# A change to a kernel

A Trainium2 kernel in raw Bass. Each change is traced through the code before it is run; then its result is given, and at the end why.

## The inputs

From the reference program:

~~~python
kernel_name = 'mk_xattn_ffn_d2_seqx_r8_c159d5'
~~~

The reference program's inputs, by name, type and shape:

~~~text
x: float32 [32, 64, 512]
ctx_4096: float32 [32, 64, 512]
mask_BxSxS2_ff1: float32 [32, 64, 64]
mask_1x1xSxS2_ff0: float32 [1, 1, 64, 64]
L0_xattn_wq: float32 [512, 4096]
L0_xattn_wk: float32 [512, 1024]
L0_xattn_wv: float32 [512, 1024]
L0_xattn_wo: float32 [4096, 512]
L0_ffn_qweight_gu: uint32 [64, 2752]
L0_ffn_qzeros_gu: uint32 [4, 344]
L0_ffn_scales_gu: float32 [4, 2752]
L0_ffn_g_idx_gu: int32 [512]
L0_ffn_qweight_down: uint32 [172, 512]
L0_ffn_qzeros_down: uint32 [10, 64]
L0_ffn_scales_down: float32 [10, 512]
L0_ffn_g_idx_down: int32 [1376]
L1_xattn_q_proj_w: float32 [4096, 512]
L1_xattn_k_proj_w: float32 [1024, 512]
L1_xattn_v_proj_w: float32 [1024, 512]
L1_xattn_o_proj_w: float32 [512, 4096]
L1_xattn_q_norm_w: float32 [128]
L1_xattn_k_norm_w: float32 [128]
L1_ffn_Wq: float32 [64, 512]
L1_ffn_Wr: float32 [48, 64]
L1_ffn_aux_keys: float32 [128, 64]
L1_ffn_aux_values: float32 [128, 512]
L1_ffn_Wvd: float32 [32, 512]
L1_ffn_Wvu: float32 [512, 32]
L1_ffn_Wu1: float32 [128, 512]
L1_ffn_bu1: float32 [128]
L1_ffn_Wu2: float32 [1, 128]
L1_ffn_bu2: float32 [1]
L1_ffn_gate_w1: float32 []
L1_ffn_gate_bias: float32 []
L1_ffn_log_rel: float32 [128]
~~~

## The kernel

This version passes the check below. Parts that the changes do not touch are left out, as marked.

~~~python
from contextlib import ExitStack
import numpy as np
import concourse.bass as bass
from concourse import mybir
F32 = mybir.dt.float32
F16 = mybir.dt.float16
BF16 = mybir.dt.bfloat16
U32 = mybir.dt.uint32
I32 = mybir.dt.int32
U8 = mybir.dt.uint8
ALU = mybir.AluOpType
ACTF = mybir.ActivationFunctionType
# ... lines 13 to 18 left out
NC = T // TC
BC = TC // SQ
INTER = 1376
NSLOT, BOT, RDIM, VB = 128, 64, 48, 32
LN_EPS = 1e-5
ISQ = float(1.0 / np.sqrt(np.float32(DH)))
# ... lines 25 to 34 left out
UNIT = [{gc: u for u, gc in enumerate(units)} for units in UNITS]
# ... lines 36 to 39 left out
    def of(self, key=None, n=1):
        self.count += n
        self.value[key] = self.count
        return self.handle
# ... lines 44 to 51 left out
        self.do, self.real, self.passed = do, real, {}
    def wait_ge(self, signal, key):
        self.wait_count(signal, signal.value[key] if self.real else 0)
# ... lines 55 to 59 left out
def build(nc, din, out):
    ctx = ExitStack()
    with ctx:
# ... lines 63 to 82 left out
        PB = [ctx.enter_context(nc.psum_tensor(f"PB{i}", [128, 512], F32)) for i in range(8)]
# ... lines 84 to 89 left out
        IDXG, IDXD = CST[:, 256:257], CST[:, 257:258]
        at = [0]
# ... lines 92 to 107 left out
        SS = words(6656, 1024).rearrange("p (a n) -> p a n", a=2)
# ... lines 109 to 131 left out
        OHD, SCD, ZPD = TB[0:64, 0:1376], TB[0:64, 1376:1888], TB[0:10, 1888:2400]
        SCT, ZPT, OHG = TB[0:64, 2400:5152], TB[0:4, 5152:7904], TB[0:64, 7904:8416]
# ... lines 134 to 143 left out
            [b[:, 4096 * c:4096 * c + 4096].bitcast(F32) for c in (2, 3) for b in (XTB, CTB)] + \
            [AR[:, 3072:5120], AR[:, 8704:10752]]
        wpos = [0]
        def tw(rows, n):
            o = wpos[0]
            wpos[0] += n
            assert wpos[0] <= 4096
            return STG[0:rows, o:o + n]
        WQM = tw(128, 256).rearrange("p (k n) -> p k n", k=4)
# ... lines 153 to 164 stand in the diff
                self.ht = x.rearrange("p (k t) -> p k t", k=4)
                self.qy, self.ug = k[:, 0:512], k[:, 512:1024]
                t4 = [v.rearrange("p (t n) -> p t n", t=4)
                      for v in (k[:, 1536:2048], x[:, 0:512], x[:, 512:1024], x[:, 1024:1536])]
                self.a, self.r, self.s, self.r2 = t4
                self.w = x[:, 1536:2048]
        PLACE = [Place(c) for c in range(NC)]
        LNS, LNM, LNV, LNR, LNC, LNN, LNK = sm(24), sm(8), sm(4), sm(4), sm(4), sm(4), sm(4)
        MXT, SMT, RCT, RSQ, HLF = sm(16), sm(16), sm(16), sm(16), sm(16)
# ... lines 174 to 198 left out
        z_mm, gu_mm, y_mm, t_mm, row_mm = [signal(n) for n in ("z_mm", "gu_mm", "y_mm", "t_mm", "row_mm")]
# ... lines 200 to 202 left out
        k_sq, q_sq, tab_hi, uq_hi, silu_ok, h_hi, t_act, x_out, squared = \
# ... lines 204 to 207 left out
        at_lo, x_add, ln_eps, ln_x, xt_lo, uq, hf, tab, k_e, k_ms, kt_lo, q_ms, l1_ok, t_dve, fin = \
# ... lines 209 to 246 left out
        def plan_ln(L, u, i, c, early=True):
            if early:
                plan(L, u - 1, 9, "ln_stats", i, c)
            for half, (norm, turn, low) in enumerate(((0, 2, 3), (3, 5, 6))):
# ... lines 251 to 253 left out
        def plan_at(L, key, *places):
            for (u, slot, *bank), stage in zip(places, (("amax", key), ("peak", key), ("scale", key), ("low", key, 0),
                                                        ("low", key, 1))):
                plan(L, u, slot, *stage, *bank)
# ... lines 258 to 291 left out
        for half in range(2):
# ... lines 293 to 317 left out
        TB_Q, TB_UP = (1, 1, 1), (2, 2, 6)
        TB_R, TB_A, TB_LG, TB_W = (2, 2, 7), (3, 3, 1), (6, 6, 4, 1), (1, 2, 4)
        TB_OUT = {0: (2, 3, 2, 3), 1: (0, 1, 5, 5), 2: (6, 3, 6, 3), 3: (1, 5, 0, 2)}
        RB_UP, RB_Q, RB_RA, RB_W = (1, 4, 1, 4), (3, 5, 3, 5), (0, 2, 0, 2), (7, 4, 7, 4)
# ... lines 322 to 349 left out
        for slot, stage in enumerate((("l1_setup", 0), ("peak", ("l1",), 4), ("scale", ("l1",)), ("l1_setup", 1))):
# ... lines 351 to 384 left out
        before = {x: LN_TILES[n - 2] for n, x in enumerate(LN_TILES) if n > 1}
# ... lines 386 to 401 left out
        def sync(sp):
            xv = din["x"].rearrange("(t p) d -> p t d", p=128)
            ov = out.rearrange("(t p) d -> p t d", p=128)
            sp.do.dma_start(CST[:, :], din["const_f"]).then_inc(cst_in.of("cst", 16), 16)
            sp.do.dma_start(SHC[:, :], din["const_u"]).then_inc(sh_in.of("sh", 16), 16)
            held = {}
            for key, areas in LOADS:
# ... lines 409 to 415 left out
                elif key[0] == "c":
                    c, i = key[1], areas[0]
                    sp.do.dma_start(AREA[i].rearrange("p (k t) -> p k t", k=4),
                                    din["ctxT"].rearrange("(k p) t -> p k t", p=128)[:, :, c * TC:(c + 1) * TC]
                                    ).then_inc(landed[i].of(key, 16), 16)
                elif key[0] == "w":
# ... lines 422 to 426 left out
                    if kind == 0:
                        sp.do.dma_start(s4, din[f"wq{L}"].rearrange("(k p) n -> p k n", p=128)[:, :, g * 512:(g + 1) * 512]
                                        ).then_inc(landed[i].of(key, 16), 16)
                    elif kind == 1:
                        s4 = AREA[i][:, 0:1024].rearrange("p (k n) -> p k n", k=4)
                        for j, nm in enumerate(("wk", "wv")):
                            sp.do.dma_start(s4[:, :, j * 128:(j + 1) * 128],
                                            din[f"{nm}{L}"].rearrange("(k p) n -> p k n", p=128)[:, :, g * 128:(g + 1) * 128]
                                            ).then_inc(landed[i].of(key, 16), 16)
                    else:
                        sp.do.dma_start(s4, din[f"wo{L}"].rearrange("(h p) n -> p h n", p=128)[:, 4 * g:4 * g + 4, :]
                                        ).then_inc(landed[i].of(key, 16), 16)
                elif key[0] == "mask":
                    src = din["mask0"].rearrange("b q k -> q b k")
# ... lines 441 to 443 left out
                elif key[0] == "tables":
                    name, n, wd = (("scales_gu", 4, 2752), ("scales_d", 10, 512))[key[1]]
                    sp.do.dma_start(STG[0:n, 0:wd], din[name]).then_inc(landed[0].of(key, 16), 16)
                    name, n, wd, o = (("qzeros_gu", 4, 344, 2752), ("qzeros_d", 10, 64, 512))[key[1]]
                    sp.do.dma_start(STG[0:n, o:o + wd].bitcast(U32), din[name]).then_inc(landed[0].of(key, 16), 16)
                    name, wd, o = (("gidx_gu", 512, 3096), ("gidx_d", INTER, 576))[key[1]]
                    sp.do.dma_start(STG[0:64, o:o + wd].bitcast(I32), din[name].unsqueeze(0).to_broadcast([64, wd])
                                    ).then_inc(landed[0].of(key, 16), 16)
                    sp.wait_ge(ln_mm, (0, NC - 1, 3))
                    sp.do.dma_start(FLAT[key[1]], din[("flat_gu", "flat_d")[key[1]]]).then_inc(landed[0].of(key, 16), 16)
                elif key[0] == "gu":
                    s, n = key[1], sum(step_tiles(key[1]))
                    q = AREA[0][:, 0:8 * n].rearrange("p (k f) -> p k f", k=4)
                    for k in range(KT):
                        for j in range(2):
                            sp.do.dma_start(q[:, k, j * n:(j + 1) * n].bitcast(U32),
                                            din["qw_gu"][16 * k:16 * k + 16, j * INTER + 256 * s:j * INTER + 256 * s + n]
                                            .unsqueeze(1).to_broadcast([16, 8, n])).then_inc(landed[0].of(key, 16), 16)
                elif key[0] == "dn":
                    s = key[1]
                    q = AREA[1][:, 0:1024].rearrange("p (j f) -> p j f", j=2)
                    for j, wd in enumerate(step_tiles(s)):
                        sp.do.dma_start(q[0:wd, j, :].bitcast(U32),
                                        din["qw_d"][32 * s + 16 * j:32 * s + 16 * j + wd // 8, :]
                                        .unsqueeze(1).to_broadcast([wd // 8, 8, D])).then_inc(landed[1].of(key, 16), 16)
                elif key[0] == "l1":
                    sp.wait_ge(lo_of(w(1, 0, 2)), (w(1, 0, 2), 3))
                    for n, name in enumerate(("qnw", "knw")):
                        sp.do.dma_start(AREA[0][:, 128 * n:128 * n + 128], din[name].to_broadcast([128, 128])
                                        ).then_inc(landed[0].of(key, 16), 16)
                    for half in range(2):
                        sp.do.dma_start(MASK1[64 * half:64 * half + 64, :], din["mask1"]).then_inc(mask1_in.of("mask1", 16), 16)
                else:
                    for dst, src in (
                        (WQM, din["wqm"].rearrange("(k p) n -> p k n", p=128)),
# ... lines 479 to 485 stand in the diff
                        (GWT, din["gate_w1"].to_broadcast([128, 1])),
                        (GBT, din["gate_bias"].to_broadcast([128, 1])),
                    ):
                        sp.do.dma_start(dst, src).then_inc(tail_in.of("tail", 16), 16)
            for c, t in OUT_ORDER:
                sp.wait_ge(*((x_out, (c, t)) if (c, t) in BY_PE else (fin, (c, t))))
                sp.do.dma_start(ov[:, 4 * c + t, :], X[:, 4 * c + t, :]).then_inc(out_done.of("out", 16), 16)
            sp.wait_ge(out_done, "out")
        def tensor(pe):
            emptied = [()] * 8
            def bank(i, *after):
                for sig, key in emptied[i]:
                    pe.wait_ge(sig, key)
                emptied[i] = after
                return PB[i]
# ... lines 501 to 507 left out
            def keys(u):
                g, c = UNITS[0][u]
                wkv = wset_of(0, g)[1]
                b = bank(2, (k_rot, u), (k_cos, u))
# ... lines 512 to 519 left out
            def values(u):
                g, c = UNITS[0][u]
                wkv = wset_of(0, g)[1]
                b = bank(3, (v_hi, (0, u, 0)), (v_lo, (0, u, 0)))
# ... lines 524 to 531 left out
            def keys_values(u, half):
                g, c = UNITS[1][u]
                wkv = wset_of(1, g)[1]
                b = bank(2 + half, (v_lo, (1, u, half)), (k_e, (u, half)))
                weights(1, g, 1)
                context(c)
                for t2 in range(2):
                    tok = slice((2 * half + t2) * 128, (2 * half + t2 + 1) * 128)
                    n = 0
                    for k in range(KT):
                        for x, y in THREE:
                            m = pe.do.matmul(b[:, t2 * 256:(t2 + 1) * 256], CT[x][c][:, k, tok], wkv[y][:, k, :],
# ... lines 544 to 546 left out
            def queries(L, u, h):
                g, c = UNITS[L][u]
                wq = wset_of(L, g)[0]
                b = bank(QB[h], (q_cos, (u, h)) if L == 0 else (q_lo, (1, u, h)))
# ... lines 551 to 561 left out
            def scores(L, u):
# ... lines 563 to 565 left out
                for pair in range(2):
                    by_pe = L == 0 and u in MASK_BY_PE
                    bk = bank(4 + pair, (s_sub if by_pe else s_out, (L, u, pair)))
# ... lines 569 to 575 left out
                    for b in range(BC):
                        for n, (x, y) in enumerate(THREE):
# ... lines 578 to 580 left out
            def turn_p(L, u):
                for pair in range(2):
                    bk = bank(4 + pair, (pt_hi, (L, u, pair)), (pt_lo, (L, u, pair)))
# ... lines 584 to 587 left out
            def output(L, u, t):
# ... lines 589 to 594 left out
                b = bank(WB_OUT[t], (x_add, (L, u, t)))
# ... lines 596 to 602 left out
            def turn_k(u):
                b = bank(4, (kt_hi, (1, u)), (kt_lo, (1, u)))
# ... lines 605 to 608 left out
            def norm_q(u):
                bk = bank(5, (q_ms, u))
# ... lines 611 to 613 left out
                for pair in range(2):
                    for b in range(BC):
                        o = bk[:, pair * BC + b:pair * BC + b + 1]
                        for n, s in enumerate((SQH, SQL)):
                            m = pe.do.matmul(o, rows_of(s, pair, b), ONEB[:, 0:1], start=n == 0, stop=n == 1)
                m.then_inc(qn_mm.of(u), 1)
            def weigh(L, u):
                vd = V[u % 2]
                for j in range(2):
                    bk = [bank(PVB[j][odd], (at_hi, (L, u, j, odd)), (at_lo, (L, u, j, odd))) for odd in range(2)]
# ... lines 624 to 629 left out
                    for jj in range(2):
                        b2 = 2 * j + jj
                        for n, (x, y) in enumerate(THREE):
                            for odd in range(2):
                                rows = slice(64 * odd, 64 * odd + 64)
                                m = pe.do.matmul(bk[odd][:, jj * 256:(jj + 1) * 256], vd[x][rows, b2, :], PT[y][rows, :, b2, :],
                                                 start=n == 0, stop=n == 2)
                    m.then_inc(pv_mm.of((L, u, j)), 1)
            def keep_warm(n, i):
                b = bank(i)
                pe.wait_ge(ones_ok, "id")
                for _ in range(n):
                    pe.do.matmul(b[:, :], IDB[:, :], IDB[:, :].unsqueeze(1).to_broadcast([128, 4, 128]), start=True, stop=True)
            def peak(key, i):
                b = bank(i, (peak_ok, key))
                pe.wait_ge(cst_in, "cst")
                pe.wait_ge(squared if key in BY_SQUARES else amax, key)
                pe.do.matmul(b[:, 0:128], PRP[key][:, 0:1].to_broadcast([128, 128]), IDN, start=True, stop=True
# ... lines 648 to 651 left out
            def ln_turn(i, c, half):
                pe.wait_ge(cst_in, "cst")
                for t, bi in zip((2 * half, 2 * half + 1), ln_banks(i, c, half)):
                    b = bank(bi, (xt_lo, (i, c, t)))
# ... lines 656 to 659 left out
            def unpack(s, k):
                n = sum(step_tiles(s))
                cols = [slice(j * INTER + 256 * s, j * INTER + 256 * s + n) for j in range(2)]
                oh = OHG[:, k * 128:(k + 1) * 128]
                iz, is_ = unpack_banks(s, k)
                bz, bs = bank(iz, (uq, (s, k, "sub"))), bank(is_, (uq, (s, k, "mul")))
                for key in (("sc", 0), ("zp", 0), ("gi", 0)):
                    pe.wait_ge(tab, key)
                for j in range(2):
                    m = pe.do.matmul(bz[:, j * n:(j + 1) * n], oh[0:4, :], ZPT[:, cols[j]], start=True, stop=True)
                m.then_inc(z_mm.of((s, k, "z")), 1)
                for j in range(2):
                    m = pe.do.matmul(bs[:, j * n:(j + 1) * n], oh, SCT[:, cols[j]], start=True, stop=True)
                m.then_inc(z_mm.of((s, k, "s")), 1)
            def unpack_d(s, j):
                wd, f0 = step_tiles(s)[j], 256 * s + 128 * j
                bz, bs = bank(4, (uq, ("d", s, j, "sub"))), bank(5, (uq, ("d", s, j, "mul")))
# ... lines 677 to 682 left out
            def gate_up(s, c, j):
# ... lines 684 to 686 left out
                for half in range(2):
                    b = bank(2 * j + half, (hf, (s, c, j)) if half else (silu_ok, (s, c, j)))
                    cols = slice(half * n + j * 128, half * n + j * 128 + wd)
                    e = 0
                    for k in range(KT):
                        pe.wait_ge(uq_hi, (s, k))
                        pe.wait_ge(uq_lo, (s, k))
                        for x, y in THREE:
                            m = pe.do.matmul(b[0:wd, :], GUW[pl][x][:, k, cols], XT[y][c][:, k, :],
# ... lines 696 to 698 left out
            def down(s, c, t01=(0, 1, 2, 3)):
# ... lines 700 to 705 left out
                for t in t01:
                    b = bank(down_bank(s, t), (x_add, ("f", s, c, t)))
                    e, last = 0, 3 * len(tiles) - 1
                    for j, wd in enumerate(tiles):
# ... lines 710 to 714 left out
            def tail_setup(part):
                if part == 0:
                    pe.wait_ge(tail_in, "tail")
                    b = bank(2, (t_act, "rk"))
                    pe.do.matmul(b[0:48, 0:128], WRT, AKT, start=True, stop=True).then_inc(t_mm.of("rk"), 1)
                    b = bank(3, (t_act, "t1"))
                    for k in range(KT):
                        m = pe.do.matmul(b[0:32, 0:128], WVD[:, k, :], AVT[:, k, :], start=k == 0, stop=k == 3)
                    m.then_inc(t_mm.of("t1"), 1)
                    b = bank(6, (t_act, "wr"))
                    pe.do.transpose(b[0:48, 0:64], WRT, IDN[0:64, 0:64]).then_inc(t_mm.of("wr"), 1)
                else:
                    b = bank(2, (t_act, "av"))
                    pe.wait_ge(t_act, "t1")
                    pe.do.matmul(b[:, :], T1T, WVU, start=True, stop=True).then_inc(t_mm.of("av"), 1)
# ... lines 730 to 736 stand in the diff
                for k in range(KT):
                    m = pe.do.transpose(b[:, k * 128:(k + 1) * 128], LNB[:, t % 2, k * 128:(k + 1) * 128], IDN)
                m.then_inc(ln_mm.of((3, c, t)), 1)
            def t_turn(c, half):
                t_turn_tile(c, 2 * half)
                t_turn_tile(c, 2 * half + 1)
            def t_q(c):
                b = bank(TB_Q[c], (t_act, ("q", c)))
                for t in range(4):
# ... lines 746 to 752 stand in the diff
                for t in range(4):
                    pe.wait_ge(t_act, ("ht", c, t))
                for k in range(KT):
                    m = pe.do.matmul(b[:, :], WU1[:, k, :], PLACE[c].ht[:, k, :], start=k == 0, stop=k == 3)
# ... lines 757 to 774 stand in the diff
                for t in range(4):
                    m = pe.do.matmul(b[:, t:t + 1], PLACE[c].ug[:, t * 128:(t + 1) * 128], WU2[:, 0:1], start=True, stop=True)
                m.then_inc(t_mm.of(("lg", c)), 1)
            def t_turn_w(c):
                p = PLACE[c]
                b = bank(TB_W[c], (t_act, ("w", c)))
                pe.wait_ge(t_act, ("exp", c))
                for t in range(4):
                    m = pe.do.transpose(b[:, t * 128:(t + 1) * 128], p.a[:, t, :], IDN)
                m.then_inc(t_mm.of(("w", c)), 1)
            def t_mean():
                b = bank(6, (t_dve, "mean"))
# ... lines 787 to 789 left out
            def t_out(c, t):
                taken = (t_act, ("res", c, t)) if c < 2 else (fin, (c, t))
                b = bank(TB_OUT[c][t], taken)
                pe.wait_ge(t_act, ("w", c) if c < 3 else ("w", c, t))
                pe.wait_ge(t_act, "av")
                pe.do.matmul(b[:, :], PLACE[c].w[:, t * 128:(t + 1) * 128], AV3, start=True, stop=True
                             ).then_inc(t_mm.of(("out", c, t)), 1)
            def t_sum(c, t):
                b = bank(SUM_BANK[c, t], (x_out, (c, t)))
# ... lines 799 to 802 left out
            def r_up(t):
                b, tok = bank(RB_UP[t], (t_act, ("u", 3, t))), slice(t * 128, (t + 1) * 128)
                pe.wait_ge(t_act, ("ht", 3, t))
                for k in range(KT):
                    m = pe.do.matmul(b[:, 0:128], WU1[:, k, :], PLACE[3].ht[:, k, tok], start=k == 0, stop=k == 3)
                m.then_inc(t_mm.of(("u", 3, t)), 1)
            def r_q(t):
                b, tok = bank(RB_Q[t], (t_act, ("q", 3, t))), slice(t * 128, (t + 1) * 128)
                pe.wait_ge(t_act, ("ht", 3, t))
                for k in range(KT):
                    m = pe.do.matmul(b[0:64, 0:128], WQM[:, k, :], PLACE[3].ht[:, k, tok], start=k == 0, stop=k == 3)
                m.then_inc(t_mm.of(("q", 3, t)), 1)
            def r_ra(t):
                b, tok = bank(RB_RA[t], (t_dve, ("a", 3, t))), slice(t * 128, (t + 1) * 128)
                pe.wait_ge(t_act, ("q", 3, t))
                pe.do.matmul(b[:, 0:128], PLACE[3].qy[0:64, tok], RKW, start=True, stop=True)
                pe.do.matmul(b[:, 128:256], PLACE[3].qy[0:64, tok], AKT, start=True, stop=True
                             ).then_inc(t_mm.of(("ra", 3, t)), 1)
            def r_lg():
                b = bank(TB_LG[3], (t_dve, ("lg", 3)))
                for t in range(4):
                    pe.wait_ge(t_act, ("u", 3, t))
                    m = pe.do.matmul(b[:, t:t + 1], PLACE[3].ug[:, t * 128:(t + 1) * 128], WU2[:, 0:1], start=True, stop=True)
                m.then_inc(t_mm.of(("lg", 3)), 1)
            def r_turn_w(t):
                b = bank(RB_W[t], (t_act, ("w", 3, t)))
                pe.wait_ge(t_act, ("exp", 3, t))
                pe.do.transpose(b[:, 0:128], PLACE[3].a[:, t, :], IDN).then_inc(t_mm.of(("w", 3, t)), 1)
# ... lines 831 to 837 left out
            def front(L, u, beside):
                if L == 0:
                    if u > 1:
                        keys(u)
# ... lines 842 to 998 left out
        def scalar(act):
            copy = ACTF.Copy
# ... lines 1001 to 1009 left out
            def high(key):
# ... lines 1011 to 1024 left out
                dst = wset_of(L, g)[kind][0]
# ... lines 1026 to 1047 left out
            def turned_k(u):
# ... lines 1049 to 1051 left out
                act.do.activation(KR[0:64, :], PB[2][64:128, :], copy).then_inc(k_rot.of((u, 0)), 1)
                act.do.activation(KR[64:128, :], PB[2][0:64, :], copy).then_inc(k_rot.of(u), 1)
# ... lines 1054 to 1059 left out
            def keys_0(u):
# ... lines 1061 to 1063 left out
                act.do.activation(KTT[0], KF, copy).then_inc(kt_hi.of((0, u)), 1)
            def turned_q(u, h):
# ... lines 1066 to 1069 left out
                act.do.activation(rt[0:64, :], b[64:128, :], copy).then_inc(q_rot.of((u, h, 0)), 1)
                act.do.activation(rt[64:128, :], b[0:64, :], copy).then_inc(q_rot.of((u, h)), 1)
            def queries_0(u, h):
# ... lines 1073 to 1075 left out
                act.do.activation(head_of(QT[0], h), by_batch(M1[h]), copy).then_inc(q_hi.of((0, u, h)), 1)
            def values_1(u, half):
# ... lines 1078 to 1081 left out
                act.do.activation(V[u % 2][0][:, 2 * half:2 * half + 2, :], src[:, :, 128:256], copy
# ... lines 1083 to 1093 left out
            def keys_1(u):
# ... lines 1095 to 1097 left out
                act.do.activation(KTT[0], PB[4][:, :], copy).then_inc(kt_hi.of((1, u)), 1)
            def queries_1(u, h):
# ... lines 1100 to 1108 left out
                act.do.activation(head_of(QT[0], h), v3, copy).then_inc(q_hi.of((1, u, h)), 1)
# ... lines 1110 to 1122 left out
            def turned_p(L, u):
                for pair in range(2):
# ... lines 1125 to 1127 left out
                    act.do.activation(PT[0][:, pair, :, :], PB[4 + pair][:, :].rearrange("p (b n) -> p b n", b=4), copy
                                      ).then_inc(pt_hi.of((L, u, pair)), 1)
            def weighed(L, u):
                for j in range(2):
# ... lines 1132 to 1136 left out
                    for odd in range(2):
                        b = PB[PVB[j][odd]]
                        hi = AT[0].rearrange("p h (b o q) -> p b o h q", o=2, q=SQ)[:, 2 * j:2 * j + 2, odd, :, :]
                        act.do.activation(hi, b[:, :].rearrange("p (b h q) -> p b h q", b=2, h=4), copy
# ... lines 1141 to 1149 left out
            def ln_turn(i, c, half):
                for t, bi in zip((2 * half, 2 * half + 1), ln_banks(i, c, half)):
# ... lines 1152 to 1158 left out
                    act.do.activation(XT[0][c][:, :, t * 128:(t + 1) * 128],
                                      PB[bi][:, :].rearrange("p (k t) -> p k t", k=4), copy).then_inc(xt_hi.of((i, c, t)), 1)
# ... lines 1161 to 1163 left out
            def table_scale(kind, part):
                n, wd, dst = ((4, 2752, SCT), (10, 512, SCD))[kind]
                if part == 3:
# ... lines 1167 to 1169 left out
                    act.do.activation(dst[0:n, :], STG[0:n, 0:wd], copy, scale=inverse(key)[0:n, :]).then_inc(tab_hi.of(kind), 1)
            def unpack_hi(s, k):
# ... lines 1172 to 1182 left out
                act.do.activation(GUW[pl][0][:, k, 0:2 * n], q, copy).then_inc(uq_hi.of((s, k)), 1)
            def unpack_d(s, j):
# ... lines 1185 to 1193 left out
                act.do.activation(DW[pl][0][0:wd, j, :], q, copy).then_inc(uq_hi.of(("d", s, j)), 1)
# ... lines 1195 to 1205 left out
            def hidden(s, c, j):
# ... lines 1207 to 1214 left out
                act.do.activation(HB[(4 * s + c) % 2][0][0:wd, j, :], SG[j][0:wd, :], copy).then_inc(h_hi.of((s, c, j)), 1)
            def tail_setup(part):
                if part == 0:
                    act.wait_ge(t_mm, "rk")
                    act.do.activation(RKT, PB[2][0:48, 0:128], copy).then_inc(t_act.of("rk"), 1)
                    act.wait_ge(t_mm, "t1")
                    act.do.activation(T1T, PB[3][0:32, 0:128], copy).then_inc(t_act.of("t1"), 1)
                    act.wait_ge(t_mm, "wr")
                    act.do.activation(WR48, PB[6][0:48, 0:64], copy).then_inc(t_act.of("wr"), 1)
                else:
# ... lines 1225 to 1231 stand in the diff
                act.do.activation(PLACE[c].ht[:, :, t * 128:(t + 1) * 128],
                                  PB[TB_TURN[c][t]][:, :].rearrange("p (k t) -> p k t", k=4), copy
                                  ).then_inc(t_act.of(("ht", c, t)), 1)
            def t_turn(c, half):
                t_turn_tile(c, 2 * half)
                t_turn_tile(c, 2 * half + 1)
# ... lines 1238 to 1244 stand in the diff
            def t_exp(c):
                act.wait_ge(t_dve, ("max", c))
                for t in range(4):
                    n = 4 * c + t
                    act.do.activation(PLACE[c].a[:, t, :], PLACE[c].a[:, t, :], ACTF.Exp, bias=NMX[:, n:n + 1],
                                      accum_out=SUMS[:, n:n + 1]).then_inc(t_act.of(("exp", c)), 1)
            def t_turn_w(c):
                act.wait_ge(t_mm, ("w", c))
                act.do.activation(PLACE[c].w, PB[TB_W[c]][:, :], copy).then_inc(t_act.of(("w", c)), 1)
# ... lines 1254 to 1264 left out
            def t_out(c, t):
                act.wait_ge(t_mm, ("out", c, t))
                act.do.activation(result(c, t), PB[TB_OUT[c][t]][:, :], copy).then_inc(t_act.of(("res", c, t)), 1)
            def t_sum(c, t):
# ... lines 1269 to 1271 left out
                act.do.activation(DIAG[c, t], IDN, copy, scale=GR[:, n:n + 1]).then_inc(t_act.of(("diag", c, t)), 1)
            def t_sum_out(c, t):
                act.wait_ge(t_mm, ("sum", c, t))
                act.do.activation(X[:, 4 * c + t, :], PB[SUM_BANK[c, t]][:, :], copy).then_inc(x_out.of((c, t)), 1)
            def r_up(t):
                tok = slice(t * 128, (t + 1) * 128)
                act.wait_ge(t_mm, ("u", 3, t))
                act.do.activation(PLACE[3].ug[:, tok], PB[RB_UP[t]][:, 0:128], ACTF.Gelu_apprx_tanh, bias=BU1
                                  ).then_inc(t_act.of(("u", 3, t)), 1)
            def r_q(t):
                tok = slice(t * 128, (t + 1) * 128)
                act.wait_ge(t_mm, ("q", 3, t))
                act.wait_ge(v_mm, (1, NU - 1, 1))
                act.do.activation(PLACE[3].qy[0:64, tok], PB[RB_Q[t]][0:64, 0:128], copy).then_inc(t_act.of(("q", 3, t)), 1)
            def r_exp(t):
                act.wait_ge(t_dve, ("max", 3, t))
                act.do.activation(PLACE[3].a[:, t, :], PLACE[3].a[:, t, :], ACTF.Exp, bias=NMX[:, 12 + t:13 + t],
                                  accum_out=SUMS[:, 12 + t:13 + t]).then_inc(t_act.of(("exp", 3, t)), 1)
            def r_turn_w(t):
                tok = slice(t * 128, (t + 1) * 128)
                act.wait_ge(t_mm, ("w", 3, t))
                act.wait_ge(t_mm, ("q", 3, t))
                act.do.activation(PLACE[3].w[:, tok], PB[RB_W[t]][:, 0:128], copy).then_inc(t_act.of(("w", 3, t)), 1)
# ... lines 1295 to 1463 left out
        def vector(dve):
# ... lines 1465 to 1558 left out
            def turned_q(u, h):
# ... lines 1560 to 1562 left out
                dve.do.tensor_tensor(by_batch(M1[h]), by_batch(PB[QB[h]][:, :]),
                                     COST.unsqueeze(1).to_broadcast([128, BC, SQ]), ALU.mult).then_inc(q_cos.of((u, h)), 1)
# ... lines 1565 to 1571 left out
            def values_1(u, half):
# ... lines 1573 to 1578 left out
                dve.do.tensor_tensor(KF.rearrange("p (t d) -> p t d", t=4)[:, tsl, :], src[:, :, 0:128],
                                     WQK.unsqueeze(1).to_broadcast([128, 2, 128]), ALU.mult).then_inc(k_e.of((u, half)), 1)
# ... lines 1581 to 1583 left out
                if half == 1:
                    dve.wait_ge(co_ok, (1, u, 1))
                    dve.do.tensor_scalar(KSS[:, :], KSS[:, :], 1.0 / DH, co(1, u, 1), ALU.mult, ALU.add).then_inc(k_ms.of(u), 1)
# ... lines 1587 to 1593 left out
            def norm_q(u):
# ... lines 1595 to 1598 left out
                dve.do.tensor_scalar(RSQ[:, :], PB[5][:, 0:16], 1.0 / DH, eco(1, g, 0), ALU.mult, ALU.add).then_inc(q_ms.of(u), 1)
# ... lines 1600 to 1629 left out
            def soft_max_1(u):
# ... lines 1631 to 1641 left out
                for pair in range(2):
                    dve.wait_ge(s_out, (1, u, pair))
                    dve.do.scalar_tensor_tensor(v[pair], v[pair], PWN[:, 2:3], MASK1.unsqueeze(1).to_broadcast([128, BC, SQ]),
                                                ALU.mult, ALU.add).then_inc(dv.of(), 1)
# ... lines 1646 to 1655 left out
            def soft_sum(L, u):
                summed = []
                for pair in range(2):
                    cols = slice(pair * BC, (pair + 1) * BC)
                    dve.wait_ge(exp_ok, (L, u, pair))
                    dve.do.tensor_reduce(SMT[:, cols], by_batch(SS[:, pair, :]), AX, ALU.add).then_inc(dv.of(), 1)
                    summed.append(dv.count)
                for pair in range(2):
                    cols = slice(pair * BC, (pair + 1) * BC)
# ... lines 1665 to 1667 left out
                    dve.do.reciprocal(RCT[:, cols], SMT[:, cols]).then_inc(rcp.of((L, u, pair)), 1)
# ... lines 1669 to 1695 left out
            def table_scale(kind, part):
                key = ("sc", kind)
                n, wd, dst = ((4, 2752, SCT), (10, 512, SCD))[kind]
# ... lines 1699 to 1704 left out
                elif part == 4:
                    dve.wait_ge(tab_hi, kind)
                    dve.do.scalar_tensor_tensor(dst[32:32 + n, :], sf, inverse(key)[0:n, :], dst[0:n, :], ALU.mult, ALU.subtract
# ... lines 1708 to 1714 left out
            def table_zeros(kind, part):
                n, wd, o, dst = ((4, 344, 2752, ZPT), (10, 64, 512, ZPD))[kind]
# ... lines 1717 to 1727 left out
                else:
                    table_free(kind)
                    dve.wait_count(dv, dv.count)
                    dve.do.tensor_scalar(dst, uz, 1.0, None, ALU.add).then_inc(tab.of(("zp", kind)), 1)
# ... lines 1732 to 1737 left out
            def table_groups(kind, part):
                n, wd, o, dst, idx = ((4, 512, 3096, OHG, IDXG), (10, INTER, 576, OHD, IDXD))[kind]
                gf = STG[0:64, o:o + wd]
                if part == 0:
                    dve.wait_ge(landed[0], ("tables", kind))
                    dve.do.tensor_scalar(IDXN[0:64, kind:kind + 1], idx[0:64, :], float(n), None, ALU.subtract).then_inc(dv.of(), 1)
                    dve.do.tensor_scalar(gf, gf.bitcast(I32), float(-n), float(n - 1), ALU.max, ALU.min
                                         ).then_inc(tab.of(("clamped", kind)), 1)
                elif part == 1:
                    dve.wait_ge(tab, ("clamped", kind))
                    table_free(kind)
                    dve.do.tensor_scalar(dst, gf, idx[0:64, :], None, ALU.is_equal).then_inc(tab.of(("ahead", kind)), 1)
                else:
                    dve.wait_ge(tab, ("ahead", kind))
                    dve.wait_count(dv, dv.count)
                    dve.do.scalar_tensor_tensor(dst, gf, IDXN[0:64, kind:kind + 1], dst, ALU.is_equal, ALU.add
# ... lines 1754 to 1786 left out
            def down(s, c, t01=(0, 1, 2, 3)):
                dve.wait_ge(tab, ("factors",))
                for t in t01:
# ... lines 1790 to 1792 left out
                    dve.do.scalar_tensor_tensor(xs, PB[down_bank(s, t)][:, :], CY[:, :], xs, ALU.mult, ALU.add
# ... lines 1794 to 1812 left out
            def t_stats_tile(c, t):
# ... lines 1814 to 1819 left out
                small(LNV[:, t:t + 1], LNM[:, 2 * t + 1:2 * t + 2], LN_EPS, None, ALU.add, ALU.bypass, ln_eps, (3, c, t))
# ... lines 1821 to 1827 left out
            def t_norm(c, half):
                t_norm_tile(c, 2 * half)
                t_norm_tile(c, 2 * half + 1)
            def t_var(c):
                v = VAR[:, 4 * c:4 * c + 4]
                for t in range(4):
                    dve.wait_ge(ln_pow, (3, c, t) if c == NC - 1 else (3, c))
                dve.do.tensor_tensor(v, LNM[:, 1:8:2], LNR[:, :], ALU.mult).then_inc(dv.of(), 1)
                dve.wait_count(dv, dv.count)
                dve.do.tensor_tensor(v, v, LNR[:, :], ALU.mult).then_inc(t_dve.of(("var", c)), 1)
            def t_ra(c):
                p = PLACE[c]
# ... lines 1840 to 1850 stand in the diff
                dve.wait_ge(t_mm, ("lg", c))
                dve.do.tensor_scalar(LGT[:, 4 * c:4 * c + 4], PB[TB_LG[c]][:, 0:4], BU2, -80.0, ALU.add, ALU.max
                                     ).then_inc(t_dve.of(("lg", c)), 1)
            def t_top(c):
                p, m8 = PLACE[c], M8[:, 32 * (c % 2):32 * (c % 2) + 32]
                dve.wait_ge(t_dve, ("r", c))
                for t in range(4):
                    dve.do.max(m8[:, 8 * t:8 * t + 8], p.r[:, t, :]).then_inc(t_dve.of(("top", c, t)), 1)
                for t in range(4):
                    dve.wait_ge(t_dve, ("top", c, t))
                    dve.do.match_replace(p.r2[:, t, :], m8[:, 8 * t:8 * t + 8], p.r[:, t, :], BIG).then_inc(t_dve.of(("cut", c)), 1)
            def t_pick(c):
                p = PLACE[c]
                dve.wait_ge(t_dve, ("cut", c))
                dve.wait_ge(t_dve, ("a", c))
                dve.do.scalar_tensor_tensor(p.a, p.r2, BIG, p.a, ALU.subtract, ALU.add).then_inc(t_dve.of(("pick", c)), 1)
            def t_exp(c):
                dve.wait_ge(t_dve, ("pick", c))
                dve.do.tensor_reduce(NMX[:, 4 * c:4 * c + 4], PLACE[c].a, AX, ALU.max, negate=True).then_inc(t_dve.of(("max", c)), 1)
# ... lines 1870 to 1880 left out
            def t_mean():
                dve.wait_ge(t_mm, "mean")
                step(TOT[:, 1:2], PB[6][:, 0:1], 1.0 / T, 1e-6, ALU.mult, ALU.add, "mean")
# ... lines 1884 to 1892 left out
            def one_over(key):
                dve.wait_ge(t_act, key)
                dve.do.tensor_scalar(VAR, VAR, 1e30, 1.0, ALU.min, ALU.add).then_inc(t_dve.of(), 1)
# ... lines 1896 to 1898 left out
            def t_gates():
                one_over("learned")
                dve.wait_ge(t_dve, "gate0")
                dve.do.scalar_tensor_tensor(GATE, VAR, 2.5, GATE, ALU.mult, ALU.add).then_inc(t_dve.of(), 1)
# ... lines 1903 to 1911 left out
            def t_out(c, t):
# ... lines 1913 to 1921 left out
                dve.do.scalar_tensor_tensor(xs, res, GR[:, 4 * c + t:4 * c + t + 1], xs, ALU.mult, ALU.add
                                            ).then_inc(fin.of((c, t)), 1)
            def r_ra(t):
                p = PLACE[3]
                dve.wait_ge(t_mm, ("u", 3, t))
                dve.wait_ge(t_mm, ("ra", 3, t))
                dve.do.scalar_tensor_tensor(p.r[:, t, :], PB[RB_RA[t]][:, 0:128], float(1.0 / np.sqrt(np.float32(RDIM))), LREL,
                                            ALU.mult, ALU.add).then_inc(t_dve.of(("r", 3, t)), 1)
                dve.do.scalar_tensor_tensor(p.a[:, t, :], PB[RB_RA[t]][:, 128:256], 0.125, LREL, ALU.mult, ALU.add
                                            ).then_inc(t_dve.of(("a", 3, t)), 1)
            def r_pick(t):
                p, m8, mx = PLACE[3], M8[:, 32 + 8 * t:40 + 8 * t], NMX[:, 12 + t:13 + t]
# ... lines 1934 to 1939 left out
                dve.do.scalar_tensor_tensor(p.a[:, t, :], p.r2[:, t, :], BIG, p.a[:, t, :], ALU.subtract, ALU.add
# ... lines 1941 to 1943 left out
            def r_lg():
                dve.wait_ge(t_mm, ("lg", 3))
                dve.do.tensor_scalar(LGT[:, 12:16], PB[TB_LG[3]][:, 0:4], BU2, -80.0, ALU.add, ALU.max).then_inc(t_dve.of(("lg", 3)), 1)
# ... lines 1947 to 2158 left out
        def gpsimd(pool):
# ... lines 2160 to 2177 left out
            def turned_k(u):
# ... lines 2179 to 2184 left out
                pool.do.tensor_tensor(KF, KF, KR, ALU.add).then_inc(k_add.of(u), 1)
            def turned_q(u, h):
                rt = by_batch(RT[h])
                pool.wait_ge(q_rot, (u, h))
                pool.do.tensor_tensor(rt, rt, SINT.unsqueeze(1).to_broadcast([128, BC, SQ]), ALU.mult).then_inc(q_sin.of((u, h)), 1)
            def queries_0(u, h):
                pool.wait_ge(q_sin, (u, h))
                pool.wait_ge(q_cos, (u, h))
                pool.do.tensor_tensor(M1[h], M1[h], RT[h], ALU.add).then_inc(q_add.of((u, h)), 1)
            def soft_norm(L, u):
                for pair in range(2):
                    v, cols = by_batch(SS[:, pair, :]), slice(pair * BC, (pair + 1) * BC)
# ... lines 2197 to 2199 left out
            def keys_1(u):
# ... lines 2201 to 2206 left out
                pool.do.tensor_tensor(kf, kf, RSK[:, :].unsqueeze(2).to_broadcast([128, 4, 128]), ALU.mult).then_inc(k_mul.of(u), 1)
# ... lines 2208 to 2215 left out
            def table_scale(kind, part):
                key = ("sc", kind)
                if part == 0:
                    dst = (SCT, SCD)[kind]
# ... lines 2220 to 2222 left out
                    pool.do.memset(dst, 0.0).then_inc(tab_z.of(kind), 1)
# ... lines 2224 to 2245 left out
            def t_norm_tile(c, t):
                xs = X[:, 4 * c + t, :]
                pool.wait_ge(ln_x, (3, c, t))
                pool.do.tensor_tensor(xs, xs, LNB[:, t % 2, :], ALU.add).then_inc(x_add2.of((c, t)), 1)
# ... lines 2250 to 2359 left out
def kernel(**inputs):
# ... lines 2361 to 2388 left out
    din = {k: nc.dram_tensor("in_" + k, v.shape, mybir.dt.from_np(v.dtype), kind="ExternalInput").ap()
# ... lines 2390 to 2394 left out
~~~

## The check

Each version is built for the chip and then run in the instruction-level simulator with its race detector on. The run must end, and the outputs must be finite and agree with the reference within bounds. A version can fail by a data race, a semaphore race, a deadlock, NaN or inf, wrong values, a read of memory that it has not written, or a refusal by the build. The simulator fills memory that was never written with NaN and refuses most reads of bytes that still belong to an earlier tile.

## Change 1, to the kernel above

~~~diff
--- before.py
+++ after.py
@@ -153,12 +153,14 @@
         WU1 = tw(128, 512).rearrange("p (k n) -> p k n", k=4)
         AVT = tw(128, 512).rearrange("p (k n) -> p k n", k=4)
         WVD = tw(128, 128).rearrange("p (k n) -> p k n", k=4)
-        WRT, AKT = tw(64, 48), tw(64, 128)
+        WRT, AKT2 = tw(64, 48), tw(128, 128)
         WVU, AV3 = tw(32, 512), tw(128, 512)
-        T1T, RKT, WR48, RKW = tw(32, 128), tw(48, 128), tw(48, 64), tw(64, 128)
+        T1T, RKT, WR48, RKW2 = tw(32, 128), tw(48, 128), tw(48, 64), tw(128, 128)
+        AKT, RKW = AKT2[0:64, :], RKW2[0:64, :]
         WU2, BU1, LREL, BU2, GWT, GBT = tw(128, 2), tw(128, 1), tw(128, 128), tw(128, 1), tw(128, 1), tw(128, 1)
         ALL1, NGW, NGB = tw(128, 128), tw(128, 1), tw(128, 1)
         M8 = tw(128, 64)
+        HALVES = [(slice(0, 64), slice(0, 256)), (slice(64, 128), slice(256, 512))]
         class Place:
             def __init__(self, c):
                 x, k = [b[:, c * 4096:(c + 1) * 4096].bitcast(F32) for b in (XTB, CTB)]
@@ -479,7 +481,7 @@
                         (WU1, din["wu1"].rearrange("(k p) n -> p k n", p=128)),
                         (AVT, din["avT"].rearrange("(k p) n -> p k n", p=128)),
                         (WVD, din["wvd"].rearrange("(k p) n -> p k n", p=128)),
-                        (WRT, din["wrT"]), (AKT, din["akT"]), (WVU, din["wvu"]),
+                        (WRT, din["wrT"]), (AKT2[0:64, :], din["akT"]), (AKT2[64:128, :], din["akT"]), (WVU, din["wvu"]),
                         (WU2[:, 0:1], din["wu2"]), (BU1, din["bu1"]),
                         (LREL, din["log_rel"].to_broadcast([128, NSLOT])),
                         (BU2, din["bu2"].to_broadcast([128, 1])),
@@ -730,7 +732,8 @@
                     b = bank(1, (t_act, "rkw"))
                     pe.wait_ge(t_act, "rk")
                     pe.wait_ge(t_act, "wr")
-                    pe.do.matmul(b[0:64, 0:128], WR48, RKT, start=True, stop=True).then_inc(t_mm.of("rkw"), 1)
+                    pe.do.matmul(b[0:64, 0:128], WR48, RKT, start=True, stop=True)
+                    pe.do.matmul(b[64:128, 0:128], WR48, RKT, start=True, stop=True).then_inc(t_mm.of("rkw"), 1)
             def t_turn_tile(c, t):
                 b = bank(TB_TURN[c][t], (t_act, ("ht", c, t)))
                 pe.wait_ge(ln_x, (3, c, t))
@@ -746,7 +749,8 @@
                     pe.wait_ge(t_act, ("ht", c, t))
                 pe.wait_ge(tail_in, "tail")
                 for k in range(KT):
-                    m = pe.do.matmul(b[0:64, :], WQM[:, k, :], PLACE[c].ht[:, k, :], start=k == 0, stop=k == 3)
+                    for rows, cols in HALVES:
+                        m = pe.do.matmul(b[rows, cols], WQM[:, k, :], PLACE[c].ht[:, k, cols], start=k == 0, stop=k == 3)
                 m.then_inc(t_mm.of(("q", c)), 1)
             def t_up(c):
                 b = bank(TB_UP[c], (t_act, ("u", c)))
@@ -757,18 +761,16 @@
                 m.then_inc(t_mm.of(("u", c)), 1)
             def t_ra(c):
                 p = PLACE[c]
-                b = bank(TB_R[c], (t_dve, ("r", c)))
                 pe.wait_ge(t_act, ("q", c))
                 pe.wait_ge(t_act, "rkw")
-                for t in range(4):
-                    tok = slice(t * 128, (t + 1) * 128)
-                    m = pe.do.matmul(b[:, tok], p.qy[0:64, tok], RKW, start=True, stop=True)
-                m.then_inc(t_mm.of(("r", c)), 1)
-                b = bank(TB_A[c], (t_dve, ("a", c)))
-                for t in range(4):
-                    tok = slice(t * 128, (t + 1) * 128)
-                    m = pe.do.matmul(b[:, tok], p.qy[0:64, tok], AKT, start=True, stop=True)
-                m.then_inc(t_mm.of(("a", c)), 1)
+                r, a = bank(TB_R[c], (t_dve, ("r", c))), bank(TB_A[c], (t_dve, ("a", c)))
+                for first, second in ((r, a), (a, r)):
+                    for t in range(2):
+                        for b, half, tile in ((first, 0, t), (second, 1, 2 + t)):
+                            rows, tok = HALVES[half][0], slice(tile * 128, (tile + 1) * 128)
+                            keys = (RKW2 if b is r else AKT2)[rows, :]
+                            m = pe.do.matmul(b[:, tok], p.qy[rows, tok], keys, start=True, stop=True)
+                m.then_inc(t_mm.of(("ra", c)), 1)
             def t_lg(c):
                 b = bank(TB_LG[c], (t_dve, ("lg", c)))
                 pe.wait_ge(t_act, ("u", c))
@@ -1225,7 +1227,7 @@
                     act.wait_ge(t_mm, "av")
                     act.do.activation(AV3, PB[2][:, :], copy).then_inc(t_act.of("av"), 1)
                     act.wait_ge(t_mm, "rkw")
-                    act.do.activation(RKW, PB[1][0:64, 0:128], copy).then_inc(t_act.of("rkw"), 1)
+                    act.do.activation(RKW2, PB[1][:, 0:128], copy).then_inc(t_act.of("rkw"), 1)
             def t_turn_tile(c, t):
                 act.wait_ge(ln_mm, (3, c, t))
                 act.wait_ge(q_mm, (1, UNIT[1][NKV - 1, c], 3))
@@ -1238,7 +1240,8 @@
             def t_q(c):
                 act.wait_ge(t_mm, ("q", c))
                 act.wait_ge(v_mm, (1, UNIT[1][NKV - 1, c], 1))
-                act.do.activation(PLACE[c].qy[0:64, :], PB[TB_Q[c]][0:64, :], copy).then_inc(t_act.of(("q", c)), 1)
+                for rows, cols in HALVES:
+                    act.do.activation(PLACE[c].qy[rows, cols], PB[TB_Q[c]][rows, cols], copy).then_inc(t_act.of(("q", c)), 1)
             def t_up(c):
                 act.wait_ge(t_mm, ("u", c))
                 act.do.activation(PLACE[c].ug, PB[TB_UP[c]][:, :], ACTF.Gelu_apprx_tanh, bias=BU1).then_inc(t_act.of(("u", c)), 1)
@@ -1840,11 +1843,11 @@
                 lrel = LREL.unsqueeze(1).to_broadcast([128, 4, NSLOT])
                 dve.wait_ge(tail_in, "tail")
                 dve.wait_ge(t_mm, ("u", c))
-                dve.wait_ge(t_mm, ("r", c))
+                dve.wait_ge(t_mm, ("ra", c))
                 dve.do.scalar_tensor_tensor(p.r, PB[TB_R[c]][:, :].rearrange("p (t n) -> p t n", t=4),
                                             float(1.0 / np.sqrt(np.float32(RDIM))), lrel, ALU.mult, ALU.add
                                             ).then_inc(t_dve.of(("r", c)), 1)
-                dve.wait_ge(t_mm, ("a", c))
+                dve.wait_ge(t_mm, ("ra", c))
                 dve.do.scalar_tensor_tensor(p.a, PB[TB_A[c]][:, :].rearrange("p (t n) -> p t n", t=4), 0.125, lrel,
                                             ALU.mult, ALU.add).then_inc(t_dve.of(("a", c)), 1)
             def t_lg(c):
~~~

### Trace

**Step 1. Hunks, in order.**
- Constants: `AKT` becomes rows 0:64 of `AKT2 = tw(128, 128)`, and `RKW` becomes rows 0:64 of `RKW2`. `HALVES` pairs partitions 0:64 with columns 0:256, and 64:128 with 256:512.
- Sync: `akT` is loaded twice, each DMA adding 16 to `tail_in`.
- PE `tail_setup(1)`: two matmuls into bank 1, partitions 0:64 and 64:128, with one increment `rkw`.
- PE `t_q`: eight matmuls of 256 columns into two partition halves of bank `TB_Q[c]`.
- PE `t_ra`: both banks are taken first, eight K=64 matmuls follow on rows 0:64 or 64:128, and one increment `("ra", c)` replaces `("r", c)` and `("a", c)`.
- ACT: `RKW2` is copied from 128 rows; `t_q` makes two copies with two increments.
- DVE `t_ra`: both waits are on `("ra", c)`.

**Step 2. Space in `STG`.** `tw` advances by `n` only, and no `n` changes. The sum is 256+512+512+128 = 1408, +48+128 = 1584, +512+512 = 2608, +128+128+64+128 = 3056, +2+1+128+1+1+1 = 3190, +128+1+1 = 3320, +64 = 3384. That is under 4096.

**Step 3. Who writes the upper rows of `AKT2` and `RKW2`?** `(AKT2[64:128, :], din["akT"])` writes the first, from the same 64x128 source. PE waits `tail_in, "tail"`, whose value is the count after the last `of`, so it includes the added 16. `RKW2` is written from `PB[1][:, 0:128]`, of which both halves are written. The area's release waits before the tail load are left out, but `WQM`, `WU1` and `AVT` in the same area already load all 128 partitions.

**Step 4. `rkw` matmuls.** `WR48` and `RKT` both start at partition 0 with K=48. The stationary operand has 64 columns, so outputs at partitions 0 and 64 are column tiles of one row tile. The Trainium skill's page on TensorE takes the column tile from the output's start partition, which makes 64 legal. Matmuls complete in program order, so the increment on the second one covers both. ACT waits on it.

**Step 5. `t_q`: do the two open groups clear each other?** At k=0: `WQM[:,0,:]` goes to `b[0:64, 0:256]` with start, then to `b[64:128, 256:512]` with start. At k=1 and 2 both accumulate, and at k=3 both stop. The PSUM page of the Trainium skill measures the cleared region as bank times written quadrants. The first group owns quadrants 0-1 and the second owns quadrants 2-3. Neither start touches the other's bits. K is 128 in both, so only the column tile changes. The groups are independent.

**Step 6. ACT copy of q.** Columns 0:256 come from rows 0:64, and columns 256:512 from rows 64:128: exactly the written parts. The unwritten corners are not read. The key `("q", c)` is registered twice, and `of` keeps the later count. For a start count v, the waits ask v+2, met only after both copies. The bank's `emptied` wait uses the same key. The writes to the upper rows of `qy` follow `v_mm (1, UNIT[1][NKV-1, c], 1)`, a wait on the context readers, which is not limited by partition. `r_q`/`r_ra` for block 3 keep using rows 0:64.

**Step 7. `t_ra` operands.** Tiles 0 and 1 take tokens 0:256 from rows 0:64; tiles 2 and 3 take tokens 256:512 from rows 64:128. Keys use the same rows, so row starts agree at 0 or 64. Every tile is written once to each bank: pass 1 gives r0, a2, r1, a3 and pass 2 gives a0, r2, a1, r3. Coverage and values are right. Each matmul is its own group, so clearing of bits by start does not matter.

**Step 8. Banks and waits.** c=0 and 1 use r=2, a=3; c=2 uses r=7, a=1. In c=2, bank 1 was last `TB_Q[2]`, released by `("q", 2)`, which PE already waits for. Could taking `a` before the r matmuls create a cycle? DVE runs r then a in one block, so a DVE release located after that block would already have blocked the old form. The order of the other blocks is left out, and no printed release that PE must meet on entering `t_ra(c)` depends on `("r", c)`. Other users of the old mm keys, if any, are in lines left out; the printed readers are both changed.

**Step 9. Is each bank written by one row tile at a time?** A K=64 operand at partition 0 occupies row groups 0-1; at partition 64 it occupies row groups 2-3. Run c=0:
1. row tile 0 -> bank 2, tile 0
2. row tile 64 -> bank 3, tile 2
3. row tile 0 -> bank 2, tile 1
4. row tile 64 -> bank 3, tile 3
5. row tile 0 -> bank 3, tile 0
6. row tile 64 -> bank 2, tile 2
7. row tile 0 -> bank 3, tile 1
8. row tile 64 -> bank 2, tile 3

Within each pass the tiles keep to separate banks. At the change of pass, items 4 and 5 are adjacent, both write bank 3 on all 128 partitions, and come from different row tiles. Nothing stands between them: no wait, and both `bank` calls came before the loop. Item 6 in bank 2 likewise follows item 3 from the other row tile, with the same absence of a wait.

**Step 10. Does in-order execution close it?** The TensorE page shows matmuls on distinct row groups starting about 4 ns apart and running together; only their starts and ends are monotone. A 128-column matmul lasts far longer than 4 ns. The PSUM page says different row tiles cannot access one bank at the same time, that software must synchronise them, and that such writes at 4 or more fp32 columns raise `PSUM_COLLISION`. Disjoint columns do not help, since the hazard is per bank and quadrant. By contrast `weigh` gives each parity its own bank, `PVB[j][odd]`. The suspicion stands at items 4 to 5, and for c=1 (bank 3) and c=2 (bank 1) too.

**Step 11. DVE side.** Reads of both banks wait for `("ra", c)`, carried by item 8. Since matmuls complete in program order, all eight are done. The second wait is redundant. No PE-against-DVE race arises.

**Step 12. Weighing.** Space, operands, waits, semaphore counts and arithmetic all come out right. The one fault is the unsynchronised switch of row tile on one PSUM bank between the two passes of `t_ra`, on every schedule. The forecast is a PSUM bank conflict reported as a data race. What remains uncertain is whether the detector treats two matmuls on one queue as concurrent; if it does not, the values would be right and the version would pass.

Verdict before the run: it fails with a data race (chance of passing: 40 in 100).

### Result

The version failed with a data race.

~~~text
PsumBankConflict: PSUM bank conflict (core 0): PE WRITE(PB3) and the earlier PE WRITE(PB3) both use PSUM bank 3, partitions 0-31, and nothing orders them: the earlier instruction is PE instruction #17102 and engine PE is only synchronized with PE instructions through #17074. PSUM collision: two Tensor Engine matmuls from different row tiles (stationary operands at SBUF partitions 64 and 0, tiling mode 64x128) write the same PSUM bank quadrant (partitions 0-127 and 0-127) without ordering. The PE array runs different row tiles of one tiling mode concurrently; on trn2 this is NRT error 1004 (PSUM_COLLISION) at 4 or more fp32 columns per matmul and silently wrong sums at 1-2 columns.
Prior Instruction I-20363 :  PE Matmult out=[dt.float32@PB3_set+384:[[512, 128], [1, 128]]] in=[dt.float32@STG_set+263600:[[4096, 64], [1, 128]], dt.float32@CTB_set+524672:[[8192, 64], [1, 128]]] start_tensor_calc=True stop_tensor_calc=True tile_size=(64, 128) tile_position=(64, 0) 
Current Instruction I-20364 :  PE Matmult out=[dt.float32@PB3_set:[[512, 128], [1, 128]]] in=[dt.float32@STG_set+1456:[[4096, 64], [1, 128]], dt.float32@CTB_set:[[8192, 64], [1, 128]]] start_tensor_calc=True stop_tensor_calc=True tile_size=(64, 128) tile_position=(0, 0) 
~~~

## Trying a fix

Steps 9 and 10 found this fault. The message's prior matmul (`PB3` column 384, row tile 64) is item 4, and its current one (`PB3` column 0, row tile 0) is item 5, in `t_ra(0)`. A completion wait between the passes must order both bank swaps.

~~~diff
--- before.py
+++ after.py
@@ -766,4 +766,7 @@
                 r, a = bank(TB_R[c], (t_dve, ("r", c))), bank(TB_A[c], (t_dve, ("a", c)))
                 for first, second in ((r, a), (a, r)):
+                    if first is a:
+                        m.then_inc(t_mm.of(("ra_first", c)), 1)
+                        pe.wait_ge(t_mm, ("ra_first", c))
                     for t in range(2):
                         for b, half, tile in ((first, 0, t), (second, 1, 2 + t)):
~~~

The increment rides on item 4, the last matmul of the first pass, and matmuls complete in order, so PE's wait covers items 3 and 4 before either bank changes row tile. Paired row tiles remain inside each pass. `of` moves later `t_mm` counts up by one per block, and keyed waits follow. The wait needs only an earlier PE matmul, so it adds no cycle. A fault in left-out code, hidden by this stop, remains possible. Chance of passing: 88 in 100.

The patched version passed the check.

The patch cures the fault: the simulator run confirms that one wait orders both bank swaps, and the patched version was not run on a chip. The packing of the two row halves and the shared `("ra", c)` increment stay. The overlap of pass two with the end of pass one is given up. `weigh` shows another way to mend it: a bank for each row half, so that no bank changes row tile; the DVE reads in `t_ra`, which take all four tiles of r or of a from one bank, would then have to change too.

## Why change 1 failed

The Trainium skill's PSUM page gives the rule: matmuls from different row tiles may not write one bank and quadrant at the same time, and software has to order them. Before the change every matmul in `t_ra` read `p.qy[0:64, tok]`, so one row tile wrote both banks and queue order was enough. The failing form would harm a chip too: error 1004 is measured for writes of this kind and width.

The trace in hindsight. Steps 9 and 10 decided it, and the result settles the doubt in step 12: the checker treats two matmuls on one queue, from different row tiles of one tiling mode, that write one bank and quadrant, as unordered. In step 8, "bank 1 was last `TB_Q[2]`" rests on left-out ordering, since `TB_W`, `TB_OUT` and `RB_UP` also name bank 1. Step 3 left the area's release waits open too. The `t_q` halves of step 5 stand unchanged in the patched version.

To carry over. When matmuls are packed on several row tiles, list for each PSUM bank and quadrant the row tile of every successive write, including across a change of pass. Writes from two row tiles of one tiling mode into one bank and quadrant need an ordering between them even when their columns are disjoint.
